# A change to a kernel

A Trainium2 kernel in raw Bass. Each change is traced through the code before it is run; then its result is given, and at the end why.

## The inputs

From the reference program:

~~~python
kernel_name = 'mk_adaln_d1_jaxref_r8_361d2b'
_drawn_inputs = setup_inputs
def setup_inputs(seed: int=0):
    np.random.seed(seed)
    _w = jnp.asarray
    def _L0_attn_setup():
        import jax, jax.numpy as jnp
        import numpy as np
        import math
        B, T, E = (2, 256, 256)
        G, QPG, D = (4, 4, 128)
        def sinusoidal_pe(t, d, dtype):
            pos = jnp.arange(t, dtype=jnp.float32)[:, None]
            i = jnp.arange(0, d, 2, dtype=jnp.float32)
            inv_freq = jnp.exp(-(jnp.log(10000.0) * i / d))
            ang = pos * inv_freq
            pe = jnp.zeros((t, d), dtype=jnp.float32)
            pe = pe.at[:, 0::2].set(jnp.sin(ang)).at[:, 1::2].set(jnp.cos(ang))
            return pe.astype(dtype)
        key = jax.random.key(seed)
        ks = jax.random.split(key, 6)
        s = lambda fan_in: 1.0 / math.sqrt(fan_in)
        return {'x': jax.random.normal(ks[0], (B, T, E), dtype=jnp.float32), 'wq': jax.random.uniform(ks[1], (E, G * QPG * D), jnp.float32, -s(E), s(E)), 'bq': jax.random.uniform(ks[2], (G * QPG * D,), jnp.float32, -s(E), s(E)), 'wkv': jax.random.uniform(ks[3], (E, 2 * G * D), jnp.float32, -s(E), s(E)), 'bkv': jax.random.uniform(ks[4], (2 * G * D,), jnp.float32, -s(E), s(E)), 'wo': jax.random.uniform(ks[5], (G * QPG * D, E), jnp.float32, -s(G * QPG * D), s(G * QPG * D))}
    _L0_attn_in = _L0_attn_setup()
    def _L0_ffn_setup():
        import jax, jax.numpy as jnp
        import numpy as np
        NUM_EXPERTS_PER_TOK = 2
        key = jax.random.key(seed)
        k1, k2, k3, k4 = jax.random.split(key, 4)
        B, S, D, O, E = (4, 256, 256, 256, 8)
        x = jax.random.normal(k1, (B, S, D), dtype=jnp.float32)
        gate_w = jax.random.normal(k2, (E, D), dtype=jnp.float32) * (1.0 / np.sqrt(D))
        expert_w = jax.random.normal(k3, (E, O, D), dtype=jnp.float32) * (1.0 / np.sqrt(D))
        expert_b = jax.random.normal(k4, (E, O), dtype=jnp.float32) * 0.01
        return {'x': x, 'gate_w': gate_w, 'expert_w': expert_w, 'expert_b': expert_b}
    _L0_ffn_in = _L0_ffn_setup()
    _L0_c = _w((lambda *s: np.random.randn(*s).astype(np.float32) * 0.05)(2, 256))
    _L0_wmod = _w((lambda *s: np.random.randn(*s).astype(np.float32) * 0.05)(256, 6 * 256) * 256 ** (-0.5))
    _d = {'L0_attn_x': _L0_attn_in['x'], 'L0_attn_wq': _L0_attn_in['wq'], 'L0_attn_bq': _L0_attn_in['bq'], 'L0_attn_wkv': _L0_attn_in['wkv'], 'L0_attn_bkv': _L0_attn_in['bkv'], 'L0_attn_wo': _L0_attn_in['wo'], 'L0_ffn_gate_w': _L0_ffn_in['gate_w'], 'L0_ffn_expert_w': _L0_ffn_in['expert_w'], 'L0_ffn_expert_b': _L0_ffn_in['expert_b'], 'L0_c': _L0_c, 'L0_wmod': _L0_wmod}
    _x0 = _d['L0_attn_x']
    _d['L0_attn_x'] = jax.random.normal(jax.random.fold_in(jax.random.key(seed), 1), (2, 1024, 256), dtype=_x0.dtype)
    del _x0
    return _d
def setup_inputs(seed=0):
    import zlib
    import numpy as np
    out = dict(_drawn_inputs(seed))
    spreads = {}
    factors = {'L0_attn_wq': 6.173,
     'L0_attn_bq': 8.0,
     'L0_attn_wkv': 3.393,
     'L0_attn_bkv': 5.693,
     'L0_attn_wo': 3.031,
     'L0_ffn_expert_b': 38.134}
    for name, (base, spread) in spreads.items():
        noise = np.random.default_rng([zlib.crc32(name.encode()), seed]).standard_normal(out[name].shape)
        drawn = base * np.exp(spread * noise) if base else spread * noise
        out[name] = jnp.asarray(drawn.astype(out[name].dtype))
    for name, factor in factors.items():
        out[name] = (out[name] * factor).astype(out[name].dtype)
    return out
~~~

## The kernel

This version passes the check below. Parts that the changes do not touch are left out, as marked.

~~~python
from contextlib import ExitStack
import numpy as np
import concourse.bass as bass
from concourse import mybir
F32 = mybir.dt.float32
F32R = mybir.dt.float32r
BF16 = mybir.dt.bfloat16
U32 = mybir.dt.uint32
ALU = mybir.AluOpType
ACT = mybir.ActivationFunctionType
AXIS_X = mybir.AxisListType.X
P = 128
B, T, E = 2, 1024, 256
G, QPG, D = 4, 4, 128
HEADS = G * QPG
KE = E // P
NT = T // P
CH = 512
NC = T // CH
TPC = CH // P
EXPERTS, O = 8, 256
EPS = 1e-5
# ... lines 23 to 34 stand in the diff
    if _w <= CH:
        PIECES.append((_i, 0, max(_w, 2 * P), True))
    else:
# ... lines 38 to 46 left out
PROBS = prob_offset(NT)
# ... lines 48 to 57 left out
def adaln_block(nc, x, wq, bq, wkv, bkv, wo, gate_w, expert_w, expert_b, c_in, wmod, out):
    ctx = ExitStack()
    with ctx:
        def sem(name):
            return ctx.enter_context(nc.semaphore(name))
        top = [-(-nc.sbuf_base // 64) * 64]
        def at(name, shape, dt, offset):
            return nc.alloc_sbuf_tensor_at(name, shape, dt, offset=offset)
        def sb(name, shape, dt=F32):
            size = int(np.prod(shape[1:])) * (2 if dt == BF16 else 4)
            offset = top[0]
            top[0] = -(-(offset + size) // 32) * 32
            assert top[0] <= nc.sbuf_usable_end, (name, top[0], nc.sbuf_usable_end)
# ... lines 71 to 76 stand in the diff
        k_hi = sb("k_hi", [P, G, T], F32R)
        k_lo = sb("k_lo", [P, G, T], F32R)
        v_hi = sb("v_hi", [P, NT, G, D], F32R)
        v_lo = sb("v_lo", [P, NT, G, D], F32R)
        acc_at = here()
        acc = sb("acc", [P, B * NT, E])
        p_at = here()
        probs = [sb(f"probs{i}", [P, PROBS]) for i in range(2)]
        pt_hi = sb("pt_hi", [P, PT, CH], F32R)
# ... lines 86 to 91 stand in the diff
        o_hi = [sb(f"o_hi{c}", [P, CH], F32R) for c in range(NC)]
        o_lo = [sb(f"o_lo{c}", [P, CH], F32R) for c in range(NC)]
        wq_raw = sb("wq_raw", [P, KE, D])
# ... lines 95 to 101 left out
        ident = sb("ident", [P, P])
# ... lines 103 to 105 left out
        silu_c = sb("silu_c", [P, KE, B])
        modt = sb("modt", [P, 4, KE, B])
        gate_t = sb("gate_t", [P, KE, EXPERTS])
# ... lines 109 to 122 left out
        rstd = at("rstd", [P, B * NT], F32, kv_at + 23424)
        ones_row = at("ones_row", [1, P], F32, kv_at + 23616)
        sig_tmp = at("sig_tmp", [P, 3, KE * B], F32, kv_at + 23552)
        wkv_hi = at("wkv_hi", [P, KE, 2 * G * D], F32R, p_at)
# ... lines 127 to 179 stand in the diff
        ps_m = ctx.enter_context(nc.psum_tensor("ps_m", [P, CH], F32))
        def kv_bank(u):
            return ps_s[:, (u % 4) // 2, (u % 2) * CH:(u % 2 + 1) * CH]
        x_in = [sem(f"x_in{i}") for i in range(4)]
        small_in, wmod_in, pos_in, wkv_in = sem("small_in"), sem("wmod_in"), sem("pos_in"), sem("wkv_in")
        const_set, pool_step, dve_step = sem("const_set"), sem("pool_step"), sem("dve_step")
        rows_t, rows_used, sig_exp, silu_set = sem("rows_t"), sem("rows_used"), sem("sig_exp"), sem("silu_set")
        modt_mm, modt_set, vb_mm, vb_set = sem("modt_mm"), sem("modt_set"), sem("vb_mm"), sem("vb_set")
        var_set, rstd_set, xn_set = sem("var_set"), sem("rstd_set"), sem("xn_set")
        ht_mm, ht_raw, ht_hi, ht_lo = sem("ht_mm"), sem("ht_raw"), sem("ht_hi"), sem("ht_lo")
        wkv_hi_set, wkv_lo_set = sem("wkv_hi_set"), sem("wkv_lo_set")
        kv_mm, kv_raw, kv_hi, kv_lo = sem("kv_mm"), sem("kv_raw"), sem("kv_hi"), sem("kv_lo")
        acc_zero = sem("acc_zero")
        wq_in, wo_in = sem("wq_in"), sem("wo_in")
        wq_cut, wo_cut, w_step = sem("wq_cut"), sem("wo_cut"), sem("w_step")
        q_mm, q_raw, q_hi_set, q_lo_set = sem("q_mm"), sem("q_raw"), sem("q_hi_set"), sem("q_lo_set")
        s_mm, max_set, exp_set = sem("s_mm"), sem("max_set"), sem("exp_set")
        t_mm, pt_hi_set, pt_lo_set, pv_mm = sem("t_mm"), sem("pt_hi_set"), sem("pt_lo_set"), sem("pv_mm")
# ... lines 198 to 206 stand in the diff
            sem("xn2_set"), sem("h2_t"), sem("h2_set"), sem("h2_hi_set"), sem("h2_lo_set"))
        gate_mm, logits_set, gate_step, gap_set, egap_set = (
            sem("gate_mm"), sem("logits_set"), sem("gate_step"), sem("gap_set"), sem("egap_set"))
        coef_set, coef_mm, coef_t_set, yb_mm, yb_set = (
            sem("coef_set"), sem("coef_mm"), sem("coef_t_set"), sem("yb_mm"), sem("yb_set"))
        moe_mm, mixed, ysum_set, ysc_set, yout_set = (
            sem("moe_mm"), sem("mixed"), sem("ysum_set"), sem("ysc_set"), sem("yout_set"))
        seen, seen_pool = sem("seen"), sem("seen_pool")
        out_done = [sem(f"out_done{i}") for i in range(2)]
        pos_dram = nc.inline_tensor(position_table(), "position_table").ap()
        x_tiles = x.rearrange("b (n p) e -> p (b n) e", p=P)
# ... lines 218 to 223 left out
        we_v = expert_w.rearrange("x (h p) d -> p x h d", p=P)
        block = ctx.enter_context(nc.Block())
        @block.sync
        def _(sp):
# ... lines 228 to 237 left out
            def load_head(n, r, g):
# ... lines 239 to 242 left out
                if not (isinstance(n, int) and n == 0):
                    sp.wait_ge(wo_cut, n)
                sp.dma_start(wo_raw[:, :], wo_h[:, bass.ds(r + g * QPG, 1), :]
                             .rearrange("d h e -> d (h e)")).then_inc(wo_in, 16)
            for b in range(B):
                for g in range(G):
                    load_head(b * HEADS + g, 0, g)
                with sp.Fori(1, QPG) as r:
                    for g in range(G):
                        load_head(r * G + (b * HEADS + g), r, g)
# ... lines 253 to 279 stand in the diff
            for i in range(2):
                sp.wait_ge(out_done[i], 16 * (B * NT // 2 + 1))
        @block.gpsimd
        def _(pool):
            pool.memset(ident[:, :], 0.0).then_inc(pool_step, 1)
# ... lines 285 to 309 left out
            def cut_head(n, par):
# ... lines 311 to 321 left out
                pool.sem_inc(seen_pool, 1)
                pool.tensor_scalar(wo_hi[par][:, :], wo_raw[:, :], 1.0, 1.0, ALU.mult, ALU.mult).then_inc(w_step, 1)
                pool.wait_ge(w_step, n * 2 + 2)
                pool.tensor_tensor(wo_lo[par][:, :], wo_raw[:, :], wo_hi[par][:, :].bitcast(F32),
                                   ALU.subtract).then_inc(wo_cut, 1)
            for b in range(B):
                cut_wkv(b)
                for g in range(G):
                    cut_head(b * HEADS + g, g % 2)
                with pool.Fori(1, QPG) as r:
                    for g in range(G):
# ... lines 333 to 344 stand in the diff
                pool.wait_ge(h2_hi_set, n + 1)
                pool.tensor_tensor(h2_lo[par][:, :, :], h2[:, par, :, :], h2_hi[par][:, :, :].bitcast(F32),
                                   ALU.subtract).then_inc(h2_lo_set, 1)
            def finish(n, b, par, use):
                pool.wait_ge(out_done[par], use * 16 + 16)
                pool.wait_ge(mixed, (n + 2) * EXPERTS)
                pool.tensor_tensor(y_sum[:, par, :], y_even[:, par, :], y_odd[:, par, :], ALU.add).then_inc(ysum_set, 1)
                pool.wait_ge(ysum_set, n + (FREE + 1))
                pool.tensor_tensor(y_sum[:, par, :], y_sum[:, par, :], gmod[:, b, 1, :], ALU.mult).then_inc(ysc_set, 1)
                pool.wait_ge(ysc_set, n + 1)
                pool.sem_inc(seen_pool, 1)
                pool.tensor_tensor(y_out[:, par, :], y_sum[:, par, :], row(n), ALU.add).then_inc(yout_set, 1)
# ... lines 357 to 377 stand in the diff
                slot(n0 + 1, 1, b, u0)
                with pool.Fori(1, NT // 2 - 1) as it:
                    slot(it * 2 + n0, 2, b, it + u0)
                    slot(it * 2 + (n0 + 1), 3, b, it + u0)
# ... lines 382 to 385 left out
        def _(pe):
# ... lines 387 to 428 left out
            def score_piece(n, par, g, q, first):
# ... lines 430 to 435 left out
                col = score_offset(i) + c0
# ... lines 437 to 443 left out
            def turn_probs(n, par, q, first):
# ... lines 445 to 449 left out
                for i in range(max(j, c * TPC), (c + 1) * TPC):
                    p0 = prob_offset(i) + j * P
                    col = (i - c * TPC) * P
                    last = pe.transpose(ps_t[:, q % 2, col:col + P], probs[par][:, p0:p0 + P], ident[:, :])
                last.then_inc(t_mm, 1)
            def weigh_values(n, g, q, first):
# ... lines 456 to 462 left out
                else:
                    lo = (max(j, c * TPC) - c * TPC) * P
                    last = product(ps_o[:, lo:CH], v, (pt_hi[:, q % PT, lo:CH], pt_lo[:, q % PT, lo:CH]),
                                   j == 0, False)
                last.then_inc(pv_mm, 1)
            def project(n, par, c, pair):
# ... lines 469 to 471 left out
                        pe.wait_ge(wo_cut, n + 1)
                for i in range(2):
                    rows = slice((2 * pair + i) * P, (2 * pair + i + 1) * P)
# ... lines 475 to 481 stand in the diff
                for q in range(NS):
                    turn_probs(n, par, q, first)
                    if nxt:
# ... lines 485 to 497 left out
                    if q == 7:
                        if prev:
                            pe.wait_ge(y_add, n * 4)
# ... lines 501 to 503 left out
                    if q == 9:
                        pe.wait_ge(y_add, n * 4 + 1)
                        project(n, par, 0, 1)
                    if q == 10 and nxt2:
                        pe.wait_ge(y_add, n * 4 + 2)
                        queries(n + 2, par, b, 0)
                    if q < LAG and prev:
# ... lines 511 to 516 stand in the diff
                if b == 0:
                    pe.wait_ge(ht_lo, B * NC * KE)
                else:
                    pe.wait_ge(exp_set, n0 * NT)
# ... lines 521 to 550 left out
                with pe.Fori(0, (HEADS - 4) // G) as it:
                    for s in range(G):
                        frame(it * G + (n0 + 1 + s), 1 + s, b)
                for l in range(HEADS - 3, HEADS):
                    frame(n0 + l, l, b)
                n = n0 + HEADS - 1
# ... lines 557 to 628 stand in the diff
            slot(B * NT - 2, 0, True)
            slot(B * NT - 1, 1, False)
        @block.scalar
        def _(act):
            def keep_hi(dst, src, scale=1.0):
                return nc.scalar.activation(dst, src, ACT.Copy, scale=scale)
# ... lines 635 to 648 left out
            def exponentials(n, par, i):
                w = (i + 1) * P
                act.wait_ge(max_set, n * NT + (i + 1))
                col = score_offset(i)
# ... lines 653 to 655 left out
            def probs_hi(n, q, first):
# ... lines 657 to 660 left out
                lo = (max(j, c * TPC) - c * TPC) * P
# ... lines 662 to 671 left out
            def frame(n, l, b):
# ... lines 673 to 675 left out
                for q in range(NS):
# ... lines 677 to 683 left out
                    if q > 0 and nxt and PIECES[q - 1][3]:
                        exponentials(n + 1, 1 - par, PIECES[q - 1][0])
                    if q == 0 and nxt:
# ... lines 687 to 692 stand in the diff
                    act.wait_ge(kv_raw, 16 * b + u + 1)
                    if u < G * NC:
                        g, c = divmod(u, NC)
# ... lines 696 to 698 left out
                    keep_hi(dst, raw[:, u % 2, :]).then_inc(kv_hi, 1)
# ... lines 700 to 705 left out
                with act.Fori(0, (HEADS - 4) // G) as it:
                    for s in range(G):
                        frame(it * G + (n0 + 1 + s), 1 + s, b)
                for l in range(HEADS - 3, HEADS):
                    frame(n0 + l, l, b)
                if b + 1 < B:
# ... lines 712 to 722 stand in the diff
                    nc.scalar.activation(h2[:, par, k, :], ps_t[:, par, k * P:(k + 1) * P], ACT.Identity,
                                         scale=modt[:, 3, k, b:b + 1], bias=modt[:, 2, k, b:b + 1]).then_inc(h2_set, 1)
                act.wait_ge(h2_set, n * KE + KE)
# ... lines 726 to 732 stand in the diff
                act.wait_ge(coef_mm, n + 1)
# ... lines 734 to 752 stand in the diff
            nc.vector.tensor_copy(qk_bias[:, :], ps_m[:, 0:HEADS + G]).then_inc(dve_step, 1)
            nc.vector.tensor_copy(gate_t[:, :, :].rearrange("p k e -> p (k e)"),
                                  ps_m[:, 64:64 + KE * EXPERTS]).then_inc(dve_step, 1)
            nc.vector.tensor_copy(silu_c[:, :, :].rearrange("p k b -> p (k b)"),
                                  ps_m[:, 32:32 + KE * B]).then_inc(rows_used, 1)
            dve.wait_ge(vb_mm, 1)
            nc.vector.tensor_copy(v_bias[:, :], ps_o[:, :]).then_inc(vb_set, 1)
            dve.wait_ge(sig_exp, 1)
            nc.vector.tensor_scalar(sig_tmp[:, 1, :], sig_tmp[:, 0, :], 1.0, None, ALU.add).then_inc(dve_step, 1)
            dve.wait_ge(dve_step, 3)
# ... lines 763 to 786 left out
            def hidden_lo(u):
                c, k = divmod(u, KE)
                part = slice(c * CH, (c + 1) * CH)
                dve.wait_ge(ht_hi, u + 1)
                nc.vector.tensor_tensor(h_lo[:, k, part], raw[:, u % 2, :], h_hi[:, k, part].bitcast(F32),
                                        ALU.subtract).then_inc(ht_lo, 1)
# ... lines 793 to 808 left out
            def kv_cut(b, u):
                hi, lo = kv_part(b, u)
                dve.wait_ge(kv_hi, 16 * b + u + 1)
                nc.vector.tensor_tensor(lo, raw[:, u % 2, :], hi.bitcast(F32), ALU.subtract).then_inc(kv_lo, 1)
            def maxima(n, par, i):
                w = (i + 1) * P
                dve.wait_ge(s_mm, n * NT + (i + 1))
                col = score_offset(i)
                nc.vector.tensor_reduce(neg_max[:, par, i:i + 1], ps_s[:, i % 2, col:col + w], AXIS_X, ALU.max,
                                        negate=True).then_inc(max_set, 1)
            def probs_lo(n, q):
                c, j = STEPS[q]
                dve.wait_ge(pt_hi_set, n * NS + (q + 1))
                lo = (max(j, c * TPC) - c * TPC) * P
# ... lines 823 to 850 left out
            def add_projection(n, par, b, c, pair):
# ... lines 852 to 854 left out
                for i in range(2):
                    tile = c * TPC + 2 * pair + i
                    row = acc[:, b * NT + tile, :]
# ... lines 858 to 860 left out
            def frame(n, l, b, r):
                par, g = l % 2, l % G
                prev, nxt, nxt2 = l > 0, l + 1 < HEADS, l + 2 < HEADS
                for q in range(NS):
# ... lines 865 to 885 left out
                    if q == 7:
                        add_projection(n, par, b, 0, 0)
                    if q == 9:
# ... lines 889 to 894 stand in the diff
                    dve.wait_ge(pos_in, 16)
                    dve.wait_ge(vb_set, 1)
                for u in range(G * NC + NT):
# ... lines 898 to 922 left out
                nc.vector.memset(acc[:, b * NT:(b + 1) * NT, :], 0.0).then_inc(acc_zero, 1)
# ... lines 924 to 927 left out
                with dve.Fori(0, (HEADS - 4) // G) as it:
                    for s in range(G):
                        frame(it * G + (n0 + 1 + s), 1 + s, b, lambda d, s=s, it=it: it + (1 + s + d) // G)
# ... lines 931 to 976 stand in the diff
                nc.vector.max(top_v[:, par, :], logits[:, par, :]).then_inc(gate_step, 1)
                dve.wait_ge(gate_step, n * 7 + 1)
                nc.vector.tensor_scalar(gap[:, par, :], top_v[:, par, 1:2], top_v[:, par, 0:1], None,
                                        ALU.subtract).then_inc(gap_set, 1)
                nc.vector.max_index(top_i[:, par, :], top_v[:, par, :], logits[:, par, :]).then_inc(gate_step, 1)
                dve.wait_ge(gate_step, n * 7 + 2)
                nc.vector.tensor_copy(top_f[:, par, :], top_i[:, par, 0:2]).then_inc(gate_step, 1)
                dve.wait_ge(egap_set, n + 1)
                nc.vector.tensor_scalar(wsum[:, par, :], egap[:, par, :], 1.0, None, ALU.add).then_inc(gate_step, 1)
                dve.wait_ge(gate_step, n * 7 + 4)
                nc.vector.reciprocal(wtop[:, par, 0:1], wsum[:, par, :]).then_inc(gate_step, 1)
                dve.wait_ge(gate_step, n * 7 + 5)
                nc.vector.tensor_tensor(wtop[:, par, 1:2], egap[:, par, :], wtop[:, par, 0:1],
                                        ALU.mult).then_inc(gate_step, 1)
                nc.vector.tensor_scalar(coef1[:, par, :], iota8[:, :], top_f[:, par, 0:1], wtop[:, par, 0:1],
                                        ALU.is_equal, ALU.mult)
                dve.wait_ge(gate_step, n * 7 + 6)
                nc.vector.tensor_scalar(coef2[:, par, :], iota8[:, :], top_f[:, par, 1:2], wtop[:, par, 1:2],
                                        ALU.is_equal, ALU.mult).then_inc(gate_step, 1)
# ... lines 996 to 1036 stand in the diff
def kernel(**inputs):
    import numpy as _np
    import concourse.bacc as _bacc
# ... lines 1040 to 1047 left out
    for i, (shape, dtype) in enumerate(_OUTS):
# ... lines 1049 to 1053 left out
~~~

## The check

Each version is built for the chip and then run in the instruction-level simulator with its race detector on. The run must end, and the outputs must be finite and agree with the reference within bounds. A version can fail by a data race, a semaphore race, a deadlock, NaN or inf, wrong values, a read of memory that it has not written, or a refusal by the build. The simulator fills memory that was never written with NaN and refuses most reads of bytes that still belong to an earlier tile.

## Change 1, to the kernel above

~~~diff
--- before.py
+++ after.py
@@ -23,12 +23,15 @@
 SCALE = float(1.0 / np.sqrt(np.float32(D)))
 MASKED = -3.0e38
 FREE = 2
+MIX = [0, 2, 1, 3, 4, 5, 6, 7]
+BANK_READ = [max(MIX.index(2 * i), MIX.index(2 * i + 1)) + 1 for i in range(EXPERTS // 2)]
 SA, CA, GA, SB, CB, GB = range(6)
 STEPS = [(c, j) for c in range(NC) for j in range((c + 1) * TPC)]
 NS = len(STEPS)
 PT = 3
 LAG = 2
 LAST_STEP = [max(q for q in range(NS) if STEPS[q][0] == c) for c in range(NC)]
+FIRST_TURN = NS - EXPERTS // 2 * KE
 PIECES = []
 for _i in range(NT):
     _w = (_i + 1) * P
@@ -71,6 +74,7 @@
             return at(name, shape, dt, offset)
         def here():
             return top[0]
+        h_at = here()
         h_hi = sb("h_hi", [P, KE, B * T], F32R)
         h_lo = sb("h_lo", [P, KE, B * T], F32R)
         kv_at = here()
@@ -86,6 +90,7 @@
         pt_lo = sb("pt_lo", [P, PT, CH], F32R)
         pz_hi = sb("pz_hi", [P, 2 * P], F32R)
         pz_lo = sb("pz_lo", [P, 2 * P], F32R)
+        q_at = here()
         q_hi = [sb(f"q_hi{i}", [P, T], F32R) for i in range(2)]
         q_lo = [sb(f"q_lo{i}", [P, T], F32R) for i in range(2)]
         raw = sb("raw", [P, 2, CH])
@@ -127,53 +132,48 @@
         wkv_lo = at("wkv_lo", [P, KE, 2 * G * D], F32R, p_at + 8192)
         wkv_raw = [at("wkv_raw0", [P, KE, 2 * G * D], F32, p_at + 4 * PROBS),
                    at("wkv_raw1", [P, KE, 2 * G * D], F32, acc_at + 8192)]
-        moe_top = [kv_at]
+        x_again = at("x_again", [P, B * NT, E], F32, h_at)
+        we_raw = at("we_raw", [P, EXPERTS, KE, E], F32, h_at + 16384)
+        we_hi = at("we_hi", [P, KE, EXPERTS, O], F32R, kv_at)
+        we_lo = at("we_lo", [P, KE, EXPERTS, O], F32R, kv_at + 16384)
+        gmod_w = at("gmod_w", [P, KE, 2, E], F32, q_at)
+        gmod = at("gmod", [P, B, 2, E], F32, q_at + 4096)
+        silu_b = at("silu_b", [P, KE, B, P], F32, q_at + 8192)
+        ebias = at("ebias", [EXPERTS, O], F32, q_at + 8192 + 2048)
+        moe_top = [p_at]
         def moe(name, shape, dt=F32):
             offset = moe_top[0]
             moe_top[0] += -(-int(np.prod(shape[1:])) * 4 // 32) * 32
-            assert moe_top[0] <= acc_at
+            assert moe_top[0] <= p_at + 8 * PROBS
             return at(name, shape, dt, offset)
-        we_raw = moe("we_raw", [P, EXPERTS, KE, E])
-        we_hi = moe("we_hi", [P, KE, EXPERTS, O], F32R)
-        we_lo = moe("we_lo", [P, KE, EXPERTS, O], F32R)
-        ebias = moe("ebias", [EXPERTS, O])
-        gmod_w = moe("gmod_w", [P, KE, 2, E])
-        moe_top2 = [p_at]
-        def moe2(name, shape, dt=F32):
-            offset = moe_top2[0]
-            moe_top2[0] += -(-int(np.prod(shape[1:])) * 4 // 32) * 32
-            assert moe_top2[0] <= p_at + 8 * PROBS
-            return at(name, shape, dt, offset)
-        silu_b = moe("silu_b", [P, KE, B, P])
         g_sign = moe("g_sign", [P, B, 2, E])
         g_size = moe("g_size", [P, B, 2, E])
-        gmod = moe2("gmod", [P, B, 2, E])
-        xin = moe2("xin", [P, 2, E])
-        xn2 = moe2("xn2", [P, 2, E])
-        h2 = moe2("h2", [P, 2, KE, P])
-        h2_hi = [moe2(f"h2_hi{i}", [P, KE, P], F32R) for i in range(2)]
-        h2_lo = [moe2(f"h2_lo{i}", [P, KE, P], F32R) for i in range(2)]
-        y_bias = moe2("y_bias", [P, 2, O])
-        y_even = moe2("y_even", [P, 2, O])
-        y_odd = moe2("y_odd", [P, 2, O])
-        y_sum = moe2("y_sum", [P, 2, O])
-        y_out = moe2("y_out", [P, 2, O])
-        st2 = moe2("st2", [P, 2, 6])
-        mv2 = moe2("mv2", [P, 2, 2])
-        ve2 = moe2("ve2", [P, 2, 1])
-        rs2 = moe2("rs2", [P, 2, 1])
-        logits = moe2("logits", [P, 2, EXPERTS])
-        top_v = moe2("top_v", [P, 2, 8])
-        top_i = moe2("top_i", [P, 2, 8], U32)
-        top_f = moe2("top_f", [P, 2, 2])
-        gap = moe2("gap", [P, 2, 1])
-        egap = moe2("egap", [P, 2, 1])
-        wsum = moe2("wsum", [P, 2, 1])
-        wtop = moe2("wtop", [P, 2, 2])
-        coef1 = moe2("coef1", [P, 2, EXPERTS])
-        coef2 = moe2("coef2", [P, 2, EXPERTS])
-        coef = moe2("coef", [P, 2, EXPERTS])
-        coef_t = moe2("coef_t", [EXPERTS, 2, P])
+        xn2 = moe("xn2", [P, 2, E])
+        h2 = moe("h2", [P, 2, KE, P])
+        h2_hi = [moe(f"h2_hi{i}", [P, KE, P], F32R) for i in range(2)]
+        h2_lo = [moe(f"h2_lo{i}", [P, KE, P], F32R) for i in range(2)]
+        st2 = moe("st2", [P, 2, 6])
+        mv2 = moe("mv2", [P, 2, 2])
+        ve2 = moe("ve2", [P, 2, 1])
+        rs2 = moe("rs2", [P, 2, 1])
+        logits = moe("logits", [P, 2, EXPERTS])
+        top_v = moe("top_v", [P, 2, 8])
+        top_i = moe("top_i", [P, 2, 8], U32)
+        top_f = moe("top_f", [P, 2, 2])
+        gap = moe("gap", [P, 2, 1])
+        egap = moe("egap", [P, 2, 1])
+        wsum = moe("wsum", [P, 2, 1])
+        wtop = moe("wtop", [P, 2, 2])
+        coef1 = moe("coef1", [P, 2, EXPERTS])
+        coef2 = moe("coef2", [P, 2, EXPERTS])
+        coef = moe("coef", [P, 2, EXPERTS])
+        assert moe_top[0] <= p_at + 4 * PROBS
+        coef_t = moe("coef_t", [EXPERTS, 2, P])
+        y_bias = moe("y_bias", [P, 2, O])
+        y_even = moe("y_even", [P, 2, O])
+        y_odd = moe("y_odd", [P, 2, O])
+        y_sum = moe("y_sum", [P, 2, O])
+        y_out = moe("y_out", [P, 2, O])
         ps_s = ctx.enter_context(nc.psum_tensor("ps_s", [P, 2, T], F32))
         ps_t = ctx.enter_context(nc.psum_tensor("ps_t", [P, 2, CH], F32))
         ps_o = ctx.enter_context(nc.psum_tensor("ps_o", [P, CH], F32))
@@ -198,9 +198,10 @@
         o_hi_set, o_lo_set = sem("o_hi_set"), sem("o_lo_set")
         rsum_set, y_mm, y_add = sem("rsum_set"), sem("y_mm"), sem("y_add")
         we_in, gmod_in = sem("we_in"), sem("gmod_in")
+        gmod_step = sem("gmod_step")
         we_t, we_hi_set, we_lo_set = sem("we_t"), sem("we_hi_set"), sem("we_lo_set")
         silu_b_set, gmod_mm, gmod_set = sem("silu_b_set"), sem("gmod_mm"), sem("gmod_set")
-        xin_in = [sem(f"xin_in{i}") for i in range(2)]
+        x_again_in = [sem(f"x_again_in{b}") for b in range(B)]
         xga_set, x1_set, ln_step, ve2_set, rs2_set = (sem("xga_set"), sem("x1_set"), sem("ln_step"),
                                                       sem("ve2_set"), sem("rs2_set"))
         xn2_set, h2_t, h2_set, h2_hi_set, h2_lo_set = (
@@ -253,27 +254,23 @@
                 if b + 1 < B:
                     sp.wait_ge(ht_lo, B * NC * KE)
                     sp.dma_start(wkv_raw[1][:, :, :], wkv_v).then_inc(wkv_in, 16)
-            sp.wait_ge(pv_mm, NS * B * HEADS)
-            sp.wait_ge(s_mm, NT * B * HEADS)
-            for i in range(2):
-                sp.dma_start(we_raw[:, 4 * i:4 * i + 4, :, :], we_v[:, 4 * i:4 * i + 4, :, :]).then_inc(we_in, 16)
-            sp.dma_start(ebias[:, :], expert_b).then_inc(gmod_in, 16)
+            sp.wait_ge(q_mm, NC * B * HEADS)
+            sp.wait_ge(s_mm, NT * (B * HEADS - 1))
             for i, m in enumerate((GA, GB)):
                 sp.dma_start(gmod_w[:, :, i, :], wmod_v[:, :, m, :]).then_inc(gmod_in, 16)
-            def load(n, par):
-                sp.wait_ge(x1_set, n + 1)
-                sp.dma_start(xin[:, par, :], x_tiles[:, bass.ds(n, 1), :]
-                             .rearrange("p n e -> p (n e)")).then_inc(xin_in[par], 16)
+            sp.dma_start(ebias[:, :], expert_b).then_inc(gmod_in, 16)
+            sp.dma_start(we_raw[:, :, :, :], we_v).then_inc(we_in, 16)
+            for b in range(B):
+                sp.dma_start(x_again[:, b * NT:(b + 1) * NT, :],
+                             x_tiles[:, b * NT:(b + 1) * NT, :]).then_inc(x_again_in[b], 16)
             def store(n, par):
                 sp.wait_ge(yout_set, n + 1)
                 sp.dma_start(out_tiles[:, bass.ds(n, 1), :].rearrange("p n e -> p (n e)"),
                              y_out[:, par, :]).then_inc(out_done[par], 16)
             for i in range(2):
                 sp.sem_inc(out_done[i], 16)
-                load(i, i)
             with sp.Fori(0, B * NT // 2 - 1) as it:
                 for par in range(2):
-                    load(it * 2 + (2 + par), par)
                     store(it * 2 + par, par)
             for par in range(2):
                 store(B * NT - 2 + par, par)
@@ -333,12 +330,13 @@
                         cut_head(r * G + (b * HEADS + g), g % 2)
             def row(n):
                 return acc[:, bass.ds(n, 1), :].rearrange("p n e -> p (n e)")
-            def residual(n, b, par, use):
+            def residual(n, b):
                 pool.tensor_tensor(row(n), row(n), gmod[:, b, 0, :], ALU.mult).then_inc(xga_set, 1)
                 pool.wait_ge(xga_set, n + 1)
-                pool.wait_ge(xin_in[par], use * 16 + 16)
                 pool.sem_inc(seen_pool, 1)
-                pool.tensor_tensor(row(n), row(n), xin[:, par, :], ALU.add).then_inc(x1_set, 1)
+                pool.tensor_tensor(row(n), row(n), x_again[:, bass.ds(n, 1), :].rearrange("p n e -> p (n e)"),
+                                   ALU.add).then_inc(x1_set, 1)
+            def inverse_deviation(n, par):
                 pool.wait_ge(ve2_set, n + 1)
                 pool.tensor_tensor(rs2[:, par, :], ve2[:, par, :], neg_half[:, 0:1], ALU.pow).then_inc(rs2_set, 1)
             def hidden_lo(n, par):
@@ -357,21 +355,28 @@
             def slot(n, l, b, use):
                 par = l % 2
                 last = b + 1 == B
+                if not (last and l + 2 >= NT):
+                    inverse_deviation(n + 2, par)
+                if not last:
+                    residual(n + NT, b + 1)
+                if not (last and l + 1 >= NT):
+                    hidden_lo(n + 1, 1 - par)
                 if l > 0:
                     finish(n - 1, b, 1 - par, use - 1 if par == 0 else use)
                 elif b > 0:
                     finish(n - 1, b - 1, 1, use - 1)
-                if not (last and l + 1 >= NT):
-                    hidden_lo(n + 1, 1 - par)
-                if not (last and l + 2 >= NT):
-                    residual(n + 2, b if l + 2 < NT else b + 1, par, use + 1)
-            pool.sem_inc(x1_set, FREE)
             pool.sem_inc(ysum_set, FREE)
             pool.wait_ge(gmod_set, 1)
+            pool.wait_ge(x_again_in[0], 16)
+            for i in range(FREE + 1):
+                residual(i, 0)
+            for i in range(FREE):
+                inverse_deviation(i, i)
+            with pool.Fori(FREE + 1, NT) as n:
+                residual(n, 0)
+            hidden_lo(0, 0)
             pool.wait_ge(y_add, 4 * B * HEADS)
-            residual(0, 0, 0, 0)
-            residual(1, 0, 1, 0)
-            hidden_lo(0, 0)
+            pool.wait_ge(x_again_in[1], 16)
             for b in range(B):
                 n0, u0 = b * NT, b * NT // 2
                 slot(n0, 0, b, u0)
@@ -475,7 +480,31 @@
                     last = product(ps_m[:, i * E:(i + 1) * E], (o_hi[c][:, rows], o_lo[c][:, rows]),
                                    (wo_hi[par][:, :], wo_lo[par][:, :]), True, True)
                 last.then_inc(y_mm, 1)
+            def turn_weights(u):
+                e2, k = divmod(u, KE)
+                if u == 0:
+                    pe.wait_ge(we_in, 16)
+                    pe.wait_ge(exp_set, NT * B * HEADS)
+                if u >= 2:
+                    pe.wait_ge(we_lo_set, u - 1)
+                for i in range(2):
+                    for h in range(KE):
+                        col = (i * KE + h) * P
+                        last = pe.transpose(kv_bank(2 + u % 2)[:, col:col + P],
+                                            we_raw[:, 2 * e2 + i, h, k * P:(k + 1) * P], ident[:, :])
+                last.then_inc(we_t, 1)
+            def modulation_rows():
+                pe.wait_ge(silu_b_set, 1)
+                pe.wait_ge(gmod_in, 48)
+                pe.wait_ge(exp_set, NT * B * HEADS - 1)
+                for b in range(B):
+                    for m in range(2):
+                        for k in range(KE):
+                            last = pe.matmul(ps_s[:, 0, (b * 2 + m) * E:(b * 2 + m + 1) * E], silu_b[:, k, b, :],
+                                             gmod_w[:, k, m, :], start=k == 0, stop=k == KE - 1)
+                last.then_inc(gmod_mm, 1)
             def frame(n, l, b):
+                very_last = b + 1 == B and l + 1 == HEADS
                 par, g = l % 2, l % G
                 prev, nxt, nxt2 = l > 0, l + 1 < HEADS, l + 2 < HEADS
                 first = isinstance(n, int) and n == 0
@@ -511,6 +540,25 @@
                         weigh_values(n - 1, (l - 1) % G, NS - LAG + q, False)
                     if q >= LAG:
                         weigh_values(n, g, q - LAG, first)
+                    if very_last and q == 1:
+                        modulation_rows()
+                    if very_last and q >= FIRST_TURN:
+                        turn_weights(q - FIRST_TURN)
+            def turn_hidden(n, par):
+                pe.wait_ge(xn2_set, n + 1)
+                for k in range(KE):
+                    last = pe.transpose(ps_t[:, par, k * P:(k + 1) * P], xn2[:, par, k * P:(k + 1) * P], ident[:, :])
+                last.then_inc(h2_t, 1)
+            def gate(n, par):
+                pe.wait_ge(h2_set, n * KE + KE)
+                if isinstance(n, int) and n == 0:
+                    pe.wait_ge(o_hi_set, NC * B * HEADS)
+                else:
+                    pe.wait_ge(logits_set, n)
+                for k in range(KE):
+                    last = pe.matmul(ps_o[:, 0:EXPERTS], h2[:, par, k, :], gate_t[:, k, :],
+                                     start=k == 0, stop=k == KE - 1)
+                last.then_inc(gate_mm, 1)
             for b in range(B):
                 n0 = b * HEADS
                 pe.wait_ge(wkv_lo_set, 4 * (b + 1))
@@ -557,72 +605,42 @@
                 for q in range(NS - LAG, NS):
                     weigh_values(n, G - 1, q, False)
                 for pair in range(2):
+                    if b + 1 == B:
+                        (turn_hidden, gate)[pair](0, 0)
                     pe.wait_ge(y_add, n * 4 + 2 + pair)
                     project(n, 1, 1, pair)
-            for u in range(EXPERTS // 2 * KE):
-                e2, k = divmod(u, KE)
-                pe.wait_ge(we_in, 32)
-                if u < 2:
-                    pe.wait_ge(pt_lo_set, NS * B * HEADS)
+            def turn_coef(n, par):
+                pe.wait_ge(coef_set, n + 1)
+                if isinstance(n, int) and n == 0:
+                    pe.wait_ge(y_add, 4 * B * HEADS)
                 else:
-                    pe.wait_ge(we_lo_set, u - 1)
-                for i in range(2):
-                    for h in range(KE):
-                        col = (i * KE + h) * P
-                        last = pe.transpose(ps_t[:, u % 2, col:col + P],
-                                            we_raw[:, 2 * e2 + i, h, k * P:(k + 1) * P], ident[:, :])
-                last.then_inc(we_t, 1)
-            pe.wait_ge(silu_b_set, 1)
-            pe.wait_ge(gmod_in, 48)
-            for b in range(B):
-                for m in range(2):
-                    for k in range(KE):
-                        last = pe.matmul(ps_s[:, 0, (b * 2 + m) * E:(b * 2 + m + 1) * E], silu_b[:, k, b, :],
-                                         gmod_w[:, k, m, :], start=k == 0, stop=k == KE - 1)
-            last.then_inc(gmod_mm, 1)
-            def turn_hidden(n, par):
-                pe.wait_ge(xn2_set, n + 1)
-                for k in range(KE):
-                    last = pe.transpose(ps_t[:, par, k * P:(k + 1) * P], xn2[:, par, k * P:(k + 1) * P], ident[:, :])
-                last.then_inc(h2_t, 1)
-            def gate(n, par):
-                pe.wait_ge(h2_set, n * KE + KE)
-                if not (isinstance(n, int) and n == 0):
                     pe.wait_ge(yb_set, n)
-                for k in range(KE):
-                    last = pe.matmul(ps_m[:, 0:EXPERTS], h2[:, par, k, :], gate_t[:, k, :],
-                                     start=k == 0, stop=k == KE - 1)
-                last.then_inc(gate_mm, 1)
+                pe.transpose(ps_m[0:EXPERTS, 0:P], coef[:, par, :], ident[:, :]).then_inc(coef_mm, 1)
             def mix_bias(n, par):
-                pe.wait_ge(coef_set, n + 1)
-                pe.transpose(ps_m[0:EXPERTS, 0:P], coef[:, par, :], ident[:, :]).then_inc(coef_mm, 1)
                 pe.wait_ge(coef_t_set, n + 1)
                 pe.matmul(ps_m[:, 0:O], coef_t[:, par, :], ebias[:, :], start=True, stop=True).then_inc(yb_mm, 1)
             def experts(n, par, e2):
                 if e2 == 0:
                     pe.wait_ge(h2_lo_set, n + 1)
-                pe.wait_ge(mixed, n * EXPERTS + 2 * (e2 + 1))
+                pe.wait_ge(mixed, n * EXPERTS + BANK_READ[e2])
                 for k in range(KE):
                     w = [t[:, k, 2 * e2:2 * e2 + 2, :].rearrange("p x o -> p (x o)") for t in (we_hi, we_lo)]
                     last = product(kv_bank(e2), (h2_hi[par][:, k, :], h2_lo[par][:, k, :]), w, k == 0, k == KE - 1)
                 last.then_inc(moe_mm, 1)
             def slot(n, par, more):
+                turn_coef(n, par)
+                experts(n, par, 0)
+                mix_bias(n, par)
                 if more:
                     turn_hidden(n + 1, 1 - par)
-                experts(n, par, 0)
                 experts(n, par, 1)
                 if more:
                     gate(n + 1, 1 - par)
                 experts(n, par, 2)
                 experts(n, par, 3)
-                if more:
-                    mix_bias(n + 1, 1 - par)
             pe.sem_inc(moe_mm, FREE * EXPERTS // 2)
             pe.wait_ge(we_lo_set, 8)
             pe.wait_ge(gmod_set, 1)
-            turn_hidden(0, 0)
-            gate(0, 0)
-            mix_bias(0, 0)
             with pe.Fori(0, B * NT // 2 - 1) as it:
                 slot(it * 2, 0, True)
                 slot(it * 2 + 1, 1, True)
@@ -687,6 +705,13 @@
                         queries_hi(n + 1, 1 - par, 1)
                     if q == 10 and nxt2:
                         queries_hi(n + 2, par, 0)
+                    if b + 1 == B and l + 1 == HEADS and q >= FIRST_TURN:
+                        weights_hi(q - FIRST_TURN)
+            def weights_hi(u):
+                e2, k = divmod(u, KE)
+                act.wait_ge(we_t, u + 1)
+                keep_hi(we_hi[:, k, 2 * e2:2 * e2 + 2, :].rearrange("p x o -> p (x o)"),
+                        kv_bank(2 + u % 2)).then_inc(we_hi_set, 1)
             for b in range(B):
                 n0 = b * HEADS
                 for u in range(G * NC + NT):
@@ -712,11 +737,6 @@
                     act.wait_ge(t_mm, (n0 + HEADS - 1) * NS)
                     cut_wkv(1)
                 output_hi(n0 + HEADS - 1, 1, False)
-            for u in range(EXPERTS // 2 * KE):
-                e2, k = divmod(u, KE)
-                act.wait_ge(we_t, u + 1)
-                keep_hi(we_hi[:, k, 2 * e2:2 * e2 + 2, :].rearrange("p x o -> p (x o)"),
-                        ps_t[:, u % 2, :]).then_inc(we_hi_set, 1)
             def stage_a(n, b, par):
                 act.wait_ge(h2_t, n + 1)
                 for k in range(KE):
@@ -726,7 +746,7 @@
                 act.wait_ge(moe_mm, (n + 1) * 4)
                 keep_hi(h2_hi[par][:, :, :], h2[:, par, :, :]).then_inc(h2_hi_set, 1)
                 act.wait_ge(gate_mm, n + 1)
-                nc.scalar.activation(logits[:, par, :], ps_m[:, 0:EXPERTS], ACT.Copy).then_inc(logits_set, 1)
+                nc.scalar.activation(logits[:, par, :], ps_o[:, 0:EXPERTS], ACT.Copy).then_inc(logits_set, 1)
                 act.wait_ge(gap_set, n + 1)
                 nc.scalar.activation(egap[:, par, :], gap[:, par, :], ACT.Exp).then_inc(egap_set, 1)
             def mix_bias(n, par):
@@ -734,19 +754,20 @@
                 nc.scalar.activation(coef_t[:, par, :], ps_m[0:EXPERTS, 0:P], ACT.Copy).then_inc(coef_t_set, 1)
                 act.wait_ge(yb_mm, n + 1)
                 nc.scalar.activation(y_bias[:, par, :], ps_m[:, 0:O], ACT.Copy).then_inc(yb_set, 1)
+            def slot(n, l, b):
+                mix_bias(n, l % 2)
+                if l + 1 < NT:
+                    stage_a(n + 1, b, (l + 1) % 2)
+                elif b + 1 < B:
+                    stage_a(n + 1, b + 1, 0)
             stage_a(0, 0, 0)
-            mix_bias(0, 0)
             for b in range(B):
                 n0 = b * NT
                 with act.Fori(0, NT // 2 - 1) as it:
-                    for par in (1, 0):
-                        stage_a(it * 2 + (n0 + 2 - par), b, par)
-                        mix_bias(it * 2 + (n0 + 2 - par), par)
-                stage_a(n0 + NT - 1, b, 1)
-                mix_bias(n0 + NT - 1, 1)
-                if b + 1 < B:
-                    stage_a(n0 + NT, b + 1, 0)
-                    mix_bias(n0 + NT, 0)
+                    for par in range(2):
+                        slot(it * 2 + (n0 + par), par, b)
+                for l in range(NT - 2, NT):
+                    slot(n0 + l, l, b)
         @block.vector
         def _(dve):
             dve.wait_ge(rows_t, 1)
@@ -889,6 +910,58 @@
                         add_projection(n, par, b, 0, 1)
                     if q == 10 and nxt2:
                         queries_raw(n + 2, (l + 2) % G, b, 0, r(2))
+                    if b + 1 == B and l + 1 == HEADS:
+                        if q == 0:
+                            repeat_silu()
+                        if 2 <= q < 6:
+                            modulation_part(q - 2)
+                        if q >= FIRST_TURN:
+                            weights_lo(q - FIRST_TURN)
+                        if q >= NS - FREE:
+                            statistics(q - NS + FREE, q - NS + FREE)
+            def repeat_silu():
+                for k in range(KE):
+                    for b in range(B):
+                        last = nc.vector.tensor_scalar(silu_b[:, k, b, :], ident[:, :], 0.0, silu_c[:, k, b:b + 1],
+                                                       ALU.mult, ALU.add)
+                last.then_inc(silu_b_set, 1)
+            def weights_lo(u):
+                e2, k = divmod(u, KE)
+                dve.wait_ge(we_hi_set, u + 1)
+                hi, lo = [t[:, k, 2 * e2:2 * e2 + 2, :].rearrange("p x o -> p (x o)") for t in (we_hi, we_lo)]
+                nc.vector.tensor_tensor(lo, kv_bank(2 + u % 2), hi.bitcast(F32), ALU.subtract).then_inc(we_lo_set, 1)
+            def modulation_part(i):
+                g = ps_s[:, 0, :]
+                sign, size, both = [t[:, :, :, :].rearrange("p b m e -> p (b m e)") for t in (g_sign, g_size, gmod)]
+                if i == 0:
+                    dve.wait_ge(gmod_mm, 1)
+                    nc.vector.tensor_scalar(sign, g, 0.0, 2.0, ALU.is_ge, ALU.mult).then_inc(gmod_step, 1)
+                elif i == 1:
+                    nc.vector.tensor_scalar(size, g, -1.0, 0.25, ALU.mult, ALU.max).then_inc(gmod_step, 1)
+                elif i == 2:
+                    dve.wait_ge(gmod_step, 2)
+                    nc.vector.tensor_tensor(size, g, size, ALU.max).then_inc(gmod_step, 1)
+                else:
+                    dve.wait_ge(gmod_step, 3)
+                    nc.vector.scalar_tensor_tensor(both, sign, -1.0, size, ALU.add, ALU.mult).then_inc(gmod_set, 1)
+            def row(n):
+                return acc[:, bass.ds(n, 1), :].rearrange("p n e -> p (n e)")
+            def statistics(n, par):
+                if not (isinstance(n, int) and n < 2):
+                    dve.wait_ge(xn2_set, n - 1)
+                dve.wait_ge(x1_set, n + 1)
+                nc.vector.bn_stats(st2[:, par, :], row(n)).then_inc(ln_step, 1)
+                dve.wait_ge(ln_step, n * 2 + (B * NT + 1))
+                dve.sem_inc(seen, 1)
+                nc.vector.bn_aggr(mv2[:, par, :], st2[:, par, :]).then_inc(ln_step, 1)
+                dve.wait_ge(ln_step, n * 2 + (B * NT + 2))
+                nc.vector.tensor_scalar(ve2[:, par, :], mv2[:, par, 1:2], EPS, None, ALU.add).then_inc(ve2_set, 1)
+            def normalise(n, par):
+                if not (isinstance(n, int) and n < 2):
+                    dve.wait_ge(h2_t, n - 1)
+                dve.wait_ge(rs2_set, n + 1)
+                nc.vector.tensor_scalar(xn2[:, par, :], row(n), mv2[:, par, 0:1], rs2[:, par, :],
+                                        ALU.subtract, ALU.mult).then_inc(xn2_set, 1)
             for b in range(B):
                 n0 = b * HEADS
                 if b == 0:
@@ -931,46 +1004,14 @@
                 for l in range(HEADS - 3, HEADS):
                     frame(n0 + l, l, b, lambda d, l=l: (l + d) // G)
                 n = n0 + HEADS - 1
+                if b + 1 == B:
+                    normalise(0, 0)
                 output_lo(n, 1)
+                if b + 1 == B:
+                    normalise(1, 1)
                 add_projection(n, 1, b, 1, 0)
                 add_projection(n, 1, b, 1, 1)
-            for k in range(KE):
-                for b in range(B):
-                    last = nc.vector.memset(silu_b[:, k, b, :], 1.0)
-            last.then_inc(dve_step, 1)
-            dve.wait_ge(dve_step, 5 + B * NT)
-            for k in range(KE):
-                for b in range(B):
-                    last = nc.vector.tensor_scalar(silu_b[:, k, b, :], silu_b[:, k, b, :], silu_c[:, k, b:b + 1],
-                                                   None, ALU.mult)
-            last.then_inc(silu_b_set, 1)
-            for u in range(EXPERTS // 2 * KE):
-                e2, k = divmod(u, KE)
-                dve.wait_ge(we_hi_set, u + 1)
-                hi, lo = [t[:, k, 2 * e2:2 * e2 + 2, :].rearrange("p x o -> p (x o)") for t in (we_hi, we_lo)]
-                nc.vector.tensor_tensor(lo, ps_t[:, u % 2, :], hi.bitcast(F32), ALU.subtract).then_inc(we_lo_set, 1)
-            flat = [t[:, :, :, :].rearrange("p b m e -> p (b m e)") for t in (g_sign, g_size, gmod)]
-            dve.wait_ge(gmod_mm, 1)
-            nc.vector.tensor_scalar(flat[0], ps_s[:, 0, :], 0.0, 2.0, ALU.is_ge, ALU.mult).then_inc(dve_step, 1)
-            nc.vector.tensor_scalar(flat[1], ps_s[:, 0, :], 0.25, None, ALU.max).then_inc(dve_step, 1)
-            nc.vector.tensor_scalar(flat[2], ps_s[:, 0, :], -1.0, 0.25, ALU.mult, ALU.max).then_inc(dve_step, 1)
-            dve.wait_ge(dve_step, 8 + B * NT)
-            nc.vector.tensor_tensor(flat[1], flat[1], flat[2], ALU.max).then_inc(dve_step, 1)
-            dve.wait_ge(dve_step, 9 + B * NT)
-            nc.vector.scalar_tensor_tensor(flat[2], flat[0], -1.0, flat[1], ALU.add, ALU.mult).then_inc(gmod_set, 1)
-            def row(n):
-                return acc[:, bass.ds(n, 1), :].rearrange("p n e -> p (n e)")
-            def normalise(n, par):
-                dve.wait_ge(x1_set, n + (FREE + 1))
-                nc.vector.bn_stats(st2[:, par, :], row(n)).then_inc(ln_step, 1)
-                dve.wait_ge(ln_step, n * 2 + (B * NT + 1))
-                dve.sem_inc(seen, 1)
-                nc.vector.bn_aggr(mv2[:, par, :], st2[:, par, :]).then_inc(ln_step, 1)
-                dve.wait_ge(ln_step, n * 2 + (B * NT + 2))
-                nc.vector.tensor_scalar(ve2[:, par, :], mv2[:, par, 1:2], EPS, None, ALU.add).then_inc(ve2_set, 1)
-                dve.wait_ge(rs2_set, n + 1)
-                nc.vector.tensor_scalar(xn2[:, par, :], row(n), mv2[:, par, 0:1], rs2[:, par, :],
-                                        ALU.subtract, ALU.mult).then_inc(xn2_set, 1)
+            statistics(FREE, 0)
             def choose(n, par):
                 dve.wait_ge(logits_set, n + 1)
                 dve.sem_inc(seen, 1)
@@ -996,41 +1037,43 @@
                 dve.wait_ge(gate_step, n * 7 + 7)
                 nc.vector.tensor_tensor(coef[:, par, :], coef1[:, par, :], coef2[:, par, :],
                                         ALU.add).then_inc(coef_set, 1)
-            def mix(n, par, experts):
-                for e in experts:
+            def mix(n, par, places):
+                for place in places:
+                    e = MIX[place]
                     if e == 0:
+                        dve.wait_ge(ysum_set, n + 1)
+                    if e == 1:
                         dve.wait_ge(yb_set, n + 1)
-                        dve.wait_ge(ysum_set, n + 1)
                     if e % 2 == 0:
                         dve.wait_ge(moe_mm, n * 4 + (4 * FREE + e // 2 + 1))
                     src = kv_bank(e // 2)[:, (e % 2) * O:(e % 2 + 1) * O]
                     y = (y_even, y_odd)[e % 2][:, par, :]
                     weight = coef[:, par, e:e + 1]
                     if e >= 2:
-                        dve.wait_ge(mixed, n * EXPERTS + (EXPERTS + e - 1))
-                    if e == 1:
+                        dve.wait_ge(mixed, n * EXPERTS + (EXPERTS + MIX.index(e - 2) + 1))
+                    if e == 0:
                         last = nc.vector.tensor_scalar(y, src, weight, None, ALU.mult)
                     else:
-                        last = nc.vector.scalar_tensor_tensor(y, src, weight, y_bias[:, par, :] if e == 0 else y,
+                        last = nc.vector.scalar_tensor_tensor(y, src, weight, y_bias[:, par, :] if e == 1 else y,
                                                               ALU.mult, ALU.add)
                     last.then_inc(mixed, 1)
-            def slot(n, par, more, more2):
-                if more2:
-                    normalise(n + 2, par)
+            def slot(n, par, ahead):
                 mix(n, par, range(0, 4))
-                if more:
+                if ahead >= 1:
                     choose(n + 1, 1 - par)
                 mix(n, par, range(4, EXPERTS))
+                if ahead >= 2:
+                    normalise(n + 2, par)
+                if ahead >= 3:
+                    statistics(n + 3, 1 - par)
             dve.sem_inc(mixed, EXPERTS)
-            dve.wait_ge(gmod_set, 1)
-            normalise(0, 0)
-            normalise(1, 1)
             choose(0, 0)
-            with dve.Fori(0, B * NT // 2 - 1) as it:
-                slot(it * 2, 0, True, True)
-                slot(it * 2 + 1, 1, True, True)
-            slot(B * NT - 2, 0, True, False)
-            slot(B * NT - 1, 1, False, False)
+            with dve.Fori(0, B * NT // 2 - 2) as it:
+                slot(it * 2, 0, 3)
+                slot(it * 2 + 1, 1, 3)
+            for ahead in range(3, -1, -1):
+                n = B * NT - 1 - ahead
+                slot(n, n % 2, ahead)
 _INS = ['L0_attn_x', 'L0_attn_wq', 'L0_attn_bq', 'L0_attn_wkv', 'L0_attn_bkv', 'L0_attn_wo', 'L0_ffn_gate_w',
         'L0_ffn_expert_w', 'L0_ffn_expert_b', 'L0_c', 'L0_wmod']
 _OUTS = [((B, T, E), 'float32')]
~~~

### Trace

**Step 1. Hunks in order.**
- Constants: `MIX`, `BANK_READ`, `FIRST_TURN = NS - 8`.
- `h_at`, `q_at` mark the starts of h_hi and q_hi.
- Aliases: x_again, we_raw over h_hi/h_lo; we_hi, we_lo over k_hi/k_lo; gmod_w, gmod, silu_b, ebias over q_hi/q_lo; the rest of the MoE over probs from p_at.
- Semaphores `gmod_step` and `x_again_in[2]` replace `xin_in`.
- Sync: loads move to `q_mm`, `s_mm` waits; per-tile x loads go.
- Pool: residual split from inverse_deviation, slot reordered.
- PE: turn_weights and modulation_rows enter the last frame; gate moves to ps_o; turn_coef is new.
- ACT: weights_hi in the last frame, logits from ps_o, slot is mix_bias then stage_a.
- DVE: silu, modulation, weights_lo, statistics in the last frame; normalise split; mix order changed.

**Step 2. Bytes.** h_hi is 2·2048·4 = 16384 bytes, h_lo the same. x_again is 16·256·4 = 16384, we_raw 8·2·256·4 = 16384 at h_at+16384, so we_raw ends at kv_at. we_hi and we_lo are 16384 each, exactly k_hi and k_lo; v starts above. q_hi[0], q_hi[1], q_lo[0], q_lo[1] are 4096 each. gmod_w fills q_hi[0]; gmod fills q_hi[1]; silu_b (2048) and ebias (1024) lie in q_lo[0].
For moe: g_sign, g_size 8192; xn2 10240; h2 12288; h2_hi 14336; h2_lo 16384; small tiles add 64+32+32+32+64·3+32·5+64·3 = 704, giving 17088. `prob_offset` is left out; the triangular width 36·128 gives PROBS 4608, 18432 bytes, and the assert holds. coef_t ends at 18112; y_out at 28352, below 36864.

**Step 3. Do the DMAs overwrite live operands?** Sync waits `q_mm` ≥ 2·32 = 64, so every query matmul, the last readers of h, has completed. `s_mm` ≥ 8·31 = 248 covers all scores of head 30, the last user of q_hi[0] and q_lo[0]. Head 31 has par 1 and uses index 1. `gmod_in` totals 3·16 = 48, the full count PE asks. we_in is one DMA, 16. Each x_again half has its own semaphore, so no partial completion can fill another's wait.

**Step 4. silu_b.** At q = 0 of frame 31, DVE writes silu_b over q_lo[0]. It already ran maxima for head 31, waiting `s_mm` above 248, so head 30's reads are past. `ident * 0.0 + silu_c` is finite; ident was set long before, through PE's rows_t. The operands are SBUF with one pointer scalar, legal.

**Step 5. modulation_rows.** PE at q = 1 waits silu_b_set, gmod_in 48 and exp_set 255. Does 255 free ps_s plane 0? Tile 6 is the seventh exponential of head 31, count 31·8+7 = 255; tile 7 sits in plane 1. The four groups cover columns 0..1023 of plane 0, each group closed before the next starts, so no partial sum is lost to cleared bits. DVE waits gmod_mm, then come sign and size; the in-place max waits gmod_step 2 and the write of gmod waits gmod_step 3; only one input is PSUM. gmod lands on q_hi[1] after gmod_mm, hence after all scores. The result is sign times max(|g|, 0.25), as before. g_sign goes over probs[0], head 30's, whose transposes finished before DVE's last pt_hi wait.

**Step 6. turn_weights.** FIRST_TURN = 12-8 = 4, u = 0..7 at q = 4..11. u = 0 waits exp_set 256, which also ends every read of K. Banks are kv_bank(2) and (3), plane 1 halves. u = 2 waits we_lo_set 1, u = 7 waits 6, so the bank's ACT and DVE reads are over.
Can it deadlock? PE q = 6 needs DVE q = 4, which needs ACT q = 4 and PE q = 4. PE q = 9 needs y_add 125 from DVE q = 7 and we_lo_set 4, also q = 7. PE q = 11 needs DVE q = 9. All point backward. DVE lines 865-885 and ACT 677-683 are left out; PE's previous-head weighing at q < 2 precedes modulation_rows, so a wait on it there cannot cycle.

**Step 7. Pool start.** gmod_set comes from DVE q = 5. Residuals 0, 1, 2 touch batch 0 rows, finished before. DVE statistics(0), (1) at q = 10, 11 wait x1_set 1, 2. inverse_deviation(0) waits ve2_set 1. Nothing in Pool needs DVE beyond q = 11 at this point. Fori gives 3..7; batch 1 rows follow y_add 128 and x_again_in[1].

**Step 8. Tail of attention.** PE: turn_hidden(0) waits xn2_set 1 from normalise(0), placed before output_lo. Then project pair 0, gate(0), project pair 1. gate needs h2_set 2 from ACT, which follows output_hi; it does not need h2_hi. ACT then waits moe_mm 4, whose `sem_inc` of 8 comes after PE's projections: PE does not wait on ACT there, so it arrives.
Is ps_o free of DVE's output_lo? gate waits only o_hi_set 64. Pair 0's product reads o_lo[1] before gate in PE order; its wait, lines 469-471, is left out, but that operand cannot be read without output_lo ordered. ps_t halves are free since weigh_values(31, 10) and (31, 11) needed pt_lo.

**Step 9. Statistics and normalise.** statistics(2) reuses par 0 and waits xn2_set 1, so mv2 and ve2 were consumed. Its ln_step waits are 21 and 22, matching 16 from the first norm plus 2 per tile. DVE slot 0 runs normalise(2), statistics(3); slot 7: 9, 10; the unrolled slots 12..15 end with statistics(15), normalise(15), choose(15). xn2 reuse waits h2_t n-1: for tile 2, value 1.

**Step 10. Mix.** BANK_READ = [3, 4, 6, 8]. PE slot n waits 8n+3 for bank 0; the total after places 0, 1, 2 of slot n-1 is 8+8(n-1)+3 = 8n+3. Expert 2 waits 8n+9, place 0; expert 3 waits 8n+11, expert 1's place 2; expert 4 waits 8n+10; expert 7 waits 8n+14. yb_set is asked at expert 1, the only reader of y_bias. y_even and y_odd reuse is held by ysum_set at place 0.

**Step 11. MoE loop, n = 5.** PE: turn_coef waits coef_set 6 (DVE slot 4) and yb_set 5, so ps_m is free; experts 0 waits h2_lo_set 6; mix_bias waits coef_t_set 6; turn_hidden(6) waits xn2_set 7 (DVE slot 4); gate(6) waits h2_set 14 and logits_set 6. ACT: mix_bias(5), then stage_a(6), waiting moe_mm 28 = 8+20, slot 4 complete. Its h2 write follows h2_t 7, issued after h2_lo_set 6, covering Pool's older read. y_bias follows yb_mm 6, after mixed 43, later than slot 3's read. Pool: inverse(7) waits ve2_set 8, from DVE slot 4. The waits form no ring. At n = 0, turn_coef waits y_add 128 for ps_m; at 15 no successor is asked for. ACT covers 0..5, 6, 7, 8..13, 14, 15; batch changes with stage_a(8, 1, 0).

**Step 12. Weighing.** No fault was followed to a failure. The riskiest access is gate(0) writing ps_o during the tail; it is closed by `pe.wait_ge(o_hi_set, NC * B * HEADS)` together with the preceding pair 0 projection's need of o_lo. Next are the DMAs over h, closed by `sp.wait_ge(q_mm, NC * B * HEADS)`. The remaining doubt lies in unprinted lines. The forecast is that the version passes.

Verdict before the run: it passes the check (chance of passing: 82 in 100).

### Result

The version passed the check.

## Why change 1 passed

A near version failed with a data race:

~~~text
RaceCondition: Single-core race (core 0)
WRITE(ve2_128) without proper synchronization with prior op READ(ve2_128) which is Pool instruction #160, but this WRITE is only synchronized with Pool instructions through #159.
Prior Instruction I-766 :  PL TensorTensor wait:S[ve2_set]>=1 out=[dt.float32@rs2_129_set:[[2, 128], [1, 1]]] in=[dt.float32@ve2_128_set:[[2, 128], [1, 1]], dt.float32@neg_half_90_set:[[16, 128], [1, 1]]] op=AluOpType.pow  update:S[rs2_set]++1
[cut]
~~~

From that version to this one:

~~~diff
--- before.py
+++ after.py
@@ -918,6 +918,6 @@
                         if q >= FIRST_TURN:
                             weights_lo(q - FIRST_TURN)
-                        if q >= NS - (FREE + 1):
-                            statistics(q - NS + FREE + 1, (q - NS + FREE + 1) % 2)
+                        if q >= NS - FREE:
+                            statistics(q - NS + FREE, q - NS + FREE)
             def repeat_silu():
                 for k in range(KE):
@@ -948,4 +948,6 @@
                 return acc[:, bass.ds(n, 1), :].rearrange("p n e -> p (n e)")
             def statistics(n, par):
+                if not (isinstance(n, int) and n < 2):
+                    dve.wait_ge(xn2_set, n - 1)
                 dve.wait_ge(x1_set, n + 1)
                 nc.vector.bn_stats(st2[:, par, :], row(n)).then_inc(ln_step, 1)
@@ -1010,4 +1012,5 @@
                 add_projection(n, 1, b, 1, 0)
                 add_projection(n, 1, b, 1, 1)
+            statistics(FREE, 0)
             def choose(n, par):
                 dve.wait_ge(logits_set, n + 1)
~~~

The tight place is the two-slot scratch `ve2`: tile 2 uses the bytes of tile 0, which Pool reads in `inverse_deviation(0)`. In the near version `statistics(2)` ran at q = 11 of the last frame. Its Pool wait, `dve.wait_ge(x1_set, n + 1)` with value 3, is met by the add of `residual(2)`, which Pool issues before the first `pow`. That orders nothing about the `pow`. The message fits: the read is the `pow` with `S[ve2_set]>=1`, Pool #160, and the write is ordered only through #159, likely that add. The writing instruction is not named; likely it is the `ve2` write of `statistics(2)`.

The passing version adds `dve.wait_ge(xn2_set, n - 1)`. For tile 2 the value is 1, given by `normalise(0)`, which itself waits `rs2_set` 1, the completion of that `pow`. The same wait covers `mv2`. `statistics(FREE, 0)` now follows `normalise(0, 0)` on the Vector queue; with the new wait but at the old place, Vector would wait on its own later instruction (not run). In the loop, `statistics(n + 3, 1 - par)` waits for `normalise(n + 1)`.

The deciding rule comes from the message and the code: a reused buffer that another engine last read may be rewritten only after a wait or an explicit drain from which that reader's completion follows, directly or, as here, through another instruction's wait.

On a chip. No chip run of this version is shown, and a pass in the simulator leaves that open.

The trace in hindsight. The forecast was right. Step 9 decided it: "statistics(2) reuses par 0 and waits xn2_set 1, so mv2 and ve2 were consumed". It closes the pair that the near version left open, though the path through `rs2_set` is not spelled out. Recounted and correct are 17088 and 28352 bytes, `BANK_READ` [3, 4, 6, 8], the `ln_step` waits 21 and 22, and `moe_mm` 28. Step 2 guessed the left-out `prob_offset`; step 6 noted the unseen frame lines, and step 8 assumed a left-out wait before the projection. The pass settles those doubts for the simulator only. Step 12 ranked `ps_o` riskiest and omitted `ve2`.

To carry over. When a per-tile step is run further ahead over two-slot scratch, check that its wait covers the last reader of the slot, directly or through another instruction's wait, not only an earlier instruction of that reader's engine, and that the increment it needs does not come later on its own queue.
